# A change to a kernel

A Trainium2 kernel in raw Bass. Each change is traced through the code before it is run; then its result is given, and at the end why.

## The inputs

From the reference program:

~~~python
kernel_name = 'mk_cond_seq_d2_seqx_r8_2ebdb4'
~~~

The reference program's inputs, by name, type and shape:

~~~text
x: float32 [8, 128, 144]
cond_1152: float32 [8, 144]
L0_cond_W_qkv: float32 [144, 432]
L0_cond_b_qkv: float32 [432]
L0_cond_W_proj: float32 [144, 144]
L0_cond_b_proj: float32 [144]
L0_cond_W_fc1: float32 [144, 576]
L0_cond_b_fc1: float32 [576]
L0_cond_W_fc2: float32 [576, 144]
L0_cond_b_fc2: float32 [144]
L0_cond_W_ada: float32 [144, 864]
L0_cond_b_ada: float32 [864]
L1_cond_qkv_w: float32 [144, 432]
L1_cond_qkv_b: float32 [432]
L1_cond_out_w: float32 [144, 144]
L1_cond_out_b: float32 [144]
L1_cond_w1: float32 [144, 576]
L1_cond_b1: float32 [576]
L1_cond_w2: float32 [576, 144]
L1_cond_b2: float32 [144]
L1_cond_ada_w: float32 [144, 864]
L1_cond_ada_b: float32 [864]
~~~

## The kernel

This version passes the check below. Parts that the changes do not touch are left out, as marked.

~~~python
import concourse.bass as bass
from concourse import mybir
from contextlib import ExitStack
def dit_two_blocks(nc, x, cond_t, w_ada, w_qkv, w_proj, w_fc1, w_fc2, marks, out):
    F32 = mybir.dt.float32
    F32R = mybir.dt.float32r
    ALU = mybir.AluOpType
    ACT = mybir.ActivationFunctionType
    AX = mybir.AxisListType
    B, T, C = x.shape
    L = w_qkv.shape[0]
    P = 128
    H = 16
    D = C // H
    R = C - P
    F = w_fc1.shape[2]
    MT = -(-F // P)
    FR = F - (MT - 1) * P
    HP = P // 4
    G = H // 4
    GB = 4
    NG = B // GB
    BANK = 512
    HALF = H * T // 2
    ODD = D + 1
    EPS = 1e-6
    SCALE = 1.0 / 3.0
    ADA = 6 * C
    AC = ADA // 4
    LO_R, HI_R, ONES, LO_A = C, C + R, C + 2 * R, 2 * P
    MAX_HI, MAX_LO = 3 * D, 3 * D + 1
    ctx = ExitStack()
    with ctx:
        def sb(name, shape, dt=F32):
            return ctx.enter_context(nc.sbuf_tensor(name, shape, dt))
        def sem(name):
            return ctx.enter_context(nc.semaphore(name))
        X = sb("X", [P, B, C])
# ... lines 39 to 69 left out
        HS = sb("HS", [P, 2, 3 * P], F32R)
        HT = sb("HT", [P, 3, T], F32R)
        HTM = sb("HTM", [P, NG, 3, GB * T], F32R)
        QK = sb("QK", [P, 3, 2 * (H * HP + 3 * D)], F32R)
        V = sb("V", [P, 4, H * HP])
        KT = sb("KT", [P, 3, G * T], F32R)
# ... lines 76 to 79 left out
        OT = sb("OT", [P, 2 * T])
# ... lines 81 to 86 left out
        GE = sb("GE", [P, NG, MT, GB * T])
        S1 = ctx.enter_context(nc.psum_tensor("S1", [P, 2 * BANK], F32))
        S2 = ctx.enter_context(nc.psum_tensor("S2", [P, 2 * BANK], F32))
        b4, b5, b6, b7 = (ctx.enter_context(nc.psum_tensor(f"bank{i}", [P, BANK], F32)) for i in (4, 5, 6, 7))
        fc1_bank = [S1[:, 0:BANK], S1[:, BANK:], S2[:, 0:BANK], S2[:, BANK:]]
        ada_bank = [fc1_bank[0], b4]
        first_mods_bank = [b6, b7, b4]
        ada_dram = nc.dram_tensor("ada_scratch", (L, HP, ADA), F32, kind="Internal").ap()
        x_in = [sem("x_first_in"), sem("x_second_in"), sem("x_rest_in")]
# ... lines 96 to 118 left out
        silu_e = sem("silu_e")
        silu_done = sem("silu_done")
        ident_ready = sem("ident_ready")
        ada_mm = sem("ada_mm")
        ada_ready = sem("ada_ready")
        masked = sem("masked")
        wq_hi = sem("wq_hi")
        wq_ready = sem("wq_ready")
        w1_hi = sem("w1_hi")
        w1_ready = sem("w1_ready")
        stats_done = sem("stats_done")
        scaled = sem("scaled")
        rstd_done = sem("rstd_done")
        h_ready = sem("h_ready")
        hs_hi = sem("hs_hi")
        hs_lo = sem("hs_lo")
        t1_done = sem("t1_done")
        ht_evac = sem("ht_evac")
        qkv_done = sem("qkv_done")
        split_done = sem("split_done")
        lo_done = sem("lo_done")
        tk_done = sem("tk_done")
        tq_done = sem("tq_done")
        kt_evac = sem("kt_evac")
        q1_evac = sem("q1_evac")
        s1_done = [sem("s1a_done"), sem("s1b_done")]
        max_done = [sem("maxa_done"), sem("maxb_done")]
        nm_done = sem("nm_done")
        t3_done = sem("t3_done")
        q2_evac = sem("q2_evac")
        s2_done = [sem("s2a_done"), sem("s2b_done")]
        exp_done = [sem("expa_done"), sem("expb_done")]
        pv_done = [sem("pva_done"), sem("pvb_done")]
        ot_evac = sem("ot_evac")
        t4_done = sem("t4_done")
        norm_done = sem("norm_done")
        t5_done = sem("t5_done")
        o_evac = sem("o_evac")
        proj_done = sem("proj_done")
        mul_done = sem("mul_done")
        x1_done = sem("x1_done")
# ... lines 160 to 164 left out
        def fc2_bank(l, b):
            return b7 if l == L - 1 and b % 2 else b4
        def ht_bank(q):
            return fc1_bank[3] if q == 1 else b5
        def s1_bank(b, half):
            return S2 if b == 0 and half == 1 else S1
        def heads(ap):
            return ap.rearrange("p (h r) -> p h r", r=HP)
        def plane(n, k):
            return QK[:, n % 3, k * (H * HP + 2 * D):k * (H * HP + 2 * D) + H * HP]
        def both(n, q_at, k_at, columns):
            step = H * HP + 2 * D + k_at - q_at
            pair = QK[:, n % 3, q_at:q_at + 2 * step].rearrange("p (k c) -> p k c", k=2)[:, :, 0:H * HP]
            return pair.rearrange("p k (h r) -> p k h r", r=HP)[:, :, :, 0:columns]
        def by_row(ap):
            return ap.rearrange("p (g j r) -> p j g r", r=HP, g=G)
        FIRST, LAST = -3, B + 1
        def norms(i):
            if i < B - 4:
                return [i + 3]
            return {B - 4: [B - 1, B], B: [i + 4, i + 5], B + 1: [i + 5]}.get(i, [i + 4])
        def split_norms(i):
            return (norms(i), []) if i == B else (norms(i)[0:1], norms(i)[1:])
        FIRST_NORMS = 3
        def k_on_scalar(b):
            return b > GB
        def transposes(i):
            return norms(i - 1) if i > FIRST else []
        block = ctx.enter_context(nc.Block())
        @block.sync
        def _(sp):
            def load(to, frm, s):
                sp.dma_start(to, frm).then_inc(s, 16)
            def load_split(raw, w, l, n, s):
                load(raw[:, 0, 0:n], w[l, 0:P, :], s)
                load(raw[0:w.shape[1] - P, 1, 0:n], w[l, P:, :], s)
            def load_ada(l, half):
                cols = slice(half * 3 * C, (half + 1) * 3 * C)
                load(wada[:, l, 0, cols], w_ada[l, 0:P, cols], wada_in[2 * l + half])
            def store_ada(l):
                sp.wait_ge(ada_ready, l + 1)
                load(ada_dram[l, :, :].rearrange("b (g c) -> g b c", g=4), ada[:, l, :], ada_out[l])
            def load_mods(mod, l, b0, b1, half, s):
                load(mod[:, b0:b1, :],
                     ada_dram[l, b0:b1, half * 3 * C:(half + 1) * 3 * C].partition_broadcast(P), s)
            def load_qkv(l):
                if l > 0:
                    sp.wait_ge(wq_ready, l)
                    sp.wait_ge(wq_rest_ready, 1)
                load_split(raw_q, w_qkv, l, 3 * C, raw_q_in)
            def load_proj(l):
                if l > 0:
                    sp.wait_ge(proj_done, B * l)
                else:
                    sp.wait_ge(wp_cleared, 1)
                load(wp[:, 0, :], w_proj[l, 0:P, :], wp_in)
                load(wp[0:R + 1, 1, :], w_proj[l, P:C + 1, :], wp_in)
            def load_fc1(l):
                if l > 0:
                    sp.wait_ge(w1_ready, l)
                load_split(raw_1, w_fc1, l, F, raw_1_in)
            def load_fc2(l):
                if l > 0:
                    sp.wait_ge(fc2_done, B * l)
                load(w2[:, 0:MT - 1, :], w_fc2[l, 0:(MT - 1) * P, :].rearrange("(m p) c -> p m c", p=P), w2_in)
                load(w2[0:FR + 1, MT - 1, :], w_fc2[l, (MT - 1) * P:F + 1, :], w2_in)
            def load_mod1(l):
                sp.wait_ge(ada_out[l], 16)
                if l > 0:
                    sp.wait_ge(mul_done, B * (l - 1) + GB)
                for k, (b0, b1) in enumerate(((0, 2), (2, 4), (4, B))):
                    if l > 0 and b1 == B:
                        sp.wait_ge(mul_done, B * l)
                    load_mods(MOD1, l, b0, b1, 0, mod1_in[k])
            def load_mod2(l, pair):
                if l > 0 and pair == 0:
                    sp.wait_ge(mul2_done, B * l)
                load_mods(MOD2, l, 2 * pair, 2 * pair + 2, 1, mod2_in[pair])
# ... lines 243 to 261 left out
            for l in range(L):
                for b in range(B):
                    sp.wait_ge(kt_evac, B * l + b + 1)
                    if b == 2:
                        load_fc2(l)
# ... lines 267 to 279 left out
        def _(pool):
            steps, masks = [0], [0]
            def link(ins):
                steps[0] += 1
                ins.then_inc(pool_step, 1)
                pool.wait_ge(pool_step, steps[0])
            def low_weights(l, part, raw, w, n, hi, ready, first=0, end=None):
                pieces = [slice(c, min(c + P, n)) for c in range(0, n, P)][first:end]
                if part == 0:
                    pool.wait_ge(hi, 2 * l + 1)
                    for c in pieces:
                        last = nc.gpsimd.tensor_scalar(split_lo[:, c], split_hi[:, c].bitcast(F32), low_row, 1.0,
                                                       ALU.mult, ALU.mult)
                    last.then_inc(masked, 1)
                elif part == 1:
                    masks[0] += 1
                    pool.wait_ge(masked, masks[0])
                    for c in pieces:
                        nc.gpsimd.tensor_tensor(w[:, 2, c], raw[:, 1, c], split_lo[:, c], ALU.subtract)
                else:
                    pool.wait_ge(hi, 2 * l + 2)
                    for c in pieces:
                        last = nc.gpsimd.tensor_tensor(w[:, 1, c], raw[:, 0, c], w[:, 0, c].bitcast(F32), ALU.subtract)
                    if end is None:
                        last.then_inc(ready, 1)
            def low_weights_first():
                n = 3 * C
                pool.wait_ge(wq_hi, 1)
                for c in range(0, n, C):
                    last = nc.gpsimd.tensor_tensor(wq[:, 1, c:c + C], raw_q[:, 0, c:c + C], wq[:, 0, c:c + C].bitcast(F32),
                                                   ALU.subtract)
                last.then_inc(wq_ready, 1)
            def inv_std(q):
                pool.wait_ge(stats_done, q + 1)
                link(nc.gpsimd.tensor_scalar(veps[:, q % 2:q % 2 + 1], mv[:, q % 2, 1:2], 1.0, EPS, ALU.mult, ALU.add))
                nc.gpsimd.tensor_tensor(rstd[:, q % 2:q % 2 + 1], veps[:, q % 2:q % 2 + 1], mhalf[:],
                                        ALU.pow).then_inc(rstd_done, 1)
            def modulate(q, l, b):
                k = slice(q % 2, q % 2 + 1)
                pool.wait_ge(rstd_done, q + 1)
                link(nc.gpsimd.tensor_scalar(shift0[:, k], mv[:, q % 2, 0:1], rstd[:, k], -1.0, ALU.mult, ALU.mult))
                link(nc.gpsimd.tensor_scalar(h1[:], X[:, b, :], rstd[:, k], shift0[:, k], ALU.mult, ALU.add))
                pool.wait_ge(mod1_in[min(b // 2, 2)], 16 * (l + 1))
                link(nc.gpsimd.tensor_tensor(h2[:], h1[:], MOD1[:, b, C:2 * C], ALU.mult))
                nc.gpsimd.tensor_tensor(hf[:, q % 2, :], h2[:], MOD1[:, b, 0:C], ALU.add).then_inc(h_ready, 1)
            def low_part(q):
                hs, h = HS[:, q % 2, :], hf[:, q % 2, :]
                pool.wait_ge(hs_hi, q + 1)
                nc.gpsimd.tensor_tensor(hs[:, LO_A:LO_A + P], h[:, 0:P], hs[:, 0:P].bitcast(F32), ALU.subtract)
                nc.gpsimd.tensor_tensor(hs[:, LO_R:LO_R + R], h[:, P:C], hs[:, P:C].bitcast(F32), ALU.subtract)
                nc.gpsimd.tensor_copy(hs[:, HI_R:HI_R + R], hs[:, P:C].bitcast(F32)).then_inc(hs_lo, 1)
            def add_residual(n, b):
                pool.wait_ge(mul_done, n + 1)
                nc.gpsimd.tensor_tensor(X[:, b, :], X[:, b, :], tmp[:, n % 2, :], ALU.add).then_inc(x1_done, 1)
            def slot(l, i):
                q0, n = 2 * B * l, B * l + i
                for q in norms(i):
                    inv_std(q0 + q)
                for q in norms(i):
                    if q < B:
                        modulate(q0 + q, l, q)
                for q in norms(i):
                    low_part(q0 + q)
                if 0 <= i - 2 < B:
                    add_residual(n - 2, i - 2)
                if 6 <= i < 9 and l + 1 < L:
                    low_weights(l + 1, i - 6, raw_q, wq, 3 * C, wq_hi, wq_ready)
                if l == 0 and i == 1:
                    low_weights(0, 2, raw_1, w1[:, 0, :, :], MT * P, w1_hi, w1_ready, 0, 3)
                if l == 0 and i == 2:
                    low_weights(0, 2, raw_1, w1[:, 0, :, :], MT * P, w1_hi, w1_ready, 3)
                if l == 0 and i == 3:
                    nc.gpsimd.memset(GE[:, :, MT - 1, :], 1.0).then_inc(pool_cleared, 1)
            nc.gpsimd.memset(mhalf[:], -0.5).then_inc(mhalf_set, 1)
            for l in range(L):
                nc.gpsimd.memset(wada[:, l, 1, :], 0.0).then_inc(wada_cleared, 1)
            link(nc.gpsimd.memset(V[:], 0.0))
            link(nc.gpsimd.memset(o[:], 0.0))
            nc.gpsimd.memset(o[:, C:C + 1], 1.0)
            nc.gpsimd.memset(V[:].rearrange("p a (h r) -> p (a h) r", r=HP)[:, :, D:D + 1], 1.0).then_inc(pool_cleared, 1)
            inv_std(0)
            low_weights_first()
            inv_std(1)
            inv_std(2)
            pool.wait_ge(const_in, 16)
            low_weights(0, 0, raw_1, w1[:, 0, :, :], MT * P, w1_hi, w1_ready)
            low_part(2)
            low_weights(0, 1, raw_1, w1[:, 0, :, :], MT * P, w1_hi, w1_ready)
            slot(0, 0)
            for l in range(L):
                for i in range(1 if l == 0 else 0, LAST + 1):
                    slot(l, i)
                inv_std(2 * B * (l + 1) - 1)
# ... lines 373 to 376 left out
        def _(act):
            def high_weights(part, l, raw, w, n, arrived, hi):
                act.wait_ge(arrived, 32 * (l + 1))
                if part == 0:
                    if hi is w1_hi:
                        act.wait_ge(wq_rest_ready, 1)
                        act.wait_ge(masked, 2 * l)
                    else:
                        act.wait_ge(masked, l)
                    nc.scalar.copy(split_hi[:, 0:n], raw[:, 1, 0:n]).then_inc(hi, 1)
                else:
                    nc.scalar.copy(w[:, 0, 0:n], raw[:, 0, 0:n]).then_inc(hi, 1)
            def high_part(q):
                act.wait_ge(h_ready, q + 1)
                if q >= 2:
                    act.wait_ge(t1_done, q - 1)
                nc.scalar.copy(HS[:, q % 2, 0:C], hf[:, q % 2, :]).then_inc(hs_hi, 1)
            def evac_ht(q, n):
                act.wait_ge(t1_done, q + 1)
                if n > 0:
                    act.wait_ge(qkv_done, n)
                nc.scalar.copy(HT[:].rearrange("p k t -> p (k t)"), ht_bank(q)[:, 0:3 * T]).then_inc(ht_evac, 1)
            def split_qkv(n):
                act.wait_ge(qkv_done, n + 1)
                if n >= 3:
                    act.wait_ge(t3_done, n - 2)
                if n >= 4:
                    act.wait_ge(pv_done[1], n - 3)
                src = b5[:, 0:2 * C].rearrange("p (k h d) -> p k h d", d=D, k=2)
                nc.scalar.copy(both(n, 0, D, 2 * D).rearrange("p k h (s d) -> p k h s d", d=D),
                               src.unsqueeze(3).broadcast_to([P, 2, H, 2, D]))
                nc.scalar.copy(heads(V[:, n % 4, :])[:, :, 0:D],
                               b5[:, 2 * C:3 * C].rearrange("p (h d) -> p h d", d=D)).then_inc(split_done, 1)
            def evac_kt(n):
                act.wait_ge(tk_done, n + 1)
                if n >= 3:
                    act.wait_ge(s2_done[1], n - 2)
                nc.scalar.copy(KT[:, n % 3, :], b6[:]).then_inc(kt_evac, 1)
            def evac_q1(n):
                act.wait_ge(tq_done, n + 1)
                if n >= 2:
                    act.wait_ge(s1_done[1], n - 1)
                nc.scalar.copy(Q1T[:, n % 2, :], b7[:]).then_inc(q1_evac, 1)
            def evac_q2(n):
                act.wait_ge(t3_done, n + 1)
                if n > 0:
                    act.wait_ge(s2_done[1], n)
                nc.scalar.copy(Q2T[:], b6[:]).then_inc(q2_evac, 1)
            def exp_half(n, half):
                act.wait_ge(s2_done[half], n + 1)
                if n > 0:
                    act.wait_ge(pv_done[half], n)
                nc.scalar.activation(Pr[:, half * HALF:(half + 1) * HALF], S2[:], ACT.Exp,
                                     scale=SCALE).then_inc(exp_done[half], 1)
            def evac_ot(n):
                act.wait_ge(pv_done[1], n + 1)
                if n > 0:
                    act.wait_ge(t4_done, n)
                nc.scalar.copy(OT[:], b7[:, 0:2 * T]).then_inc(ot_evac, 1)
            def evac_o(n):
                act.wait_ge(t5_done, n + 1)
                if n > 0:
                    act.wait_ge(proj_done, n)
                nc.scalar.copy(oT[:].rearrange("p k t -> p (k t)"), b4[:, 0:2 * T]).then_inc(o_evac, 1)
            def evac_htm(q, n):
                act.wait_ge(t1_done, q + 1)
                gg, g, c = n // GB, n // GB % NG, n % GB * T
                if gg >= NG:
                    act.wait_ge(fc1_done, MT * (gg - 1))
                nc.scalar.copy(HTM[:, g, :, c:c + T],
                               b5[:, 0:3 * T].rearrange("p (k t) -> p k t", k=3)).then_inc(ht_evac, 1)
            def gelu(gg, g, m):
                act.wait_ge(fc1_done, MT * gg + m + 1)
                if gg >= NG:
                    act.wait_ge(fc2_done, GB * (gg - 1))
                if gg == 0 and m == MT - 1:
                    act.wait_ge(pool_cleared, 2)
                rows = P if m < MT - 1 else FR
                nc.scalar.activation(GE[0:rows, g, m, :], fc1_bank[(MT * g + m) % 4][0:rows, :],
                                     ACT.Gelu_apprx_tanh).then_inc(gelu_done, 1)
            def finish_ada(l):
                act.wait_ge(ada_mm, l + 1)
                nc.scalar.copy(ada[:, l, :], ada_bank[l][:, 0:AC]).then_inc(ada_ready, 1)
            def slot(l, i):
                q0, n0 = 2 * B * l, B * l
                if l == 0 and i == 1:
                    exp_half(n0, 0)
                if 0 <= i + 1 < B and k_on_scalar(i + 1):
                    evac_kt(n0 + i + 1)
                for q in transposes(i)[0:1]:
                    if q < B:
                        evac_ht(q0 + q, n0 + q)
                    else:
                        evac_htm(q0 + q, n0 + q - B)
                if i == LAST:
                    nc.scalar.activation(table[:], mhalf[:], ACT.Gelu_apprx_tanh)
                if 0 <= i + 1 < B:
                    evac_q1(n0 + i + 1)
                if l > 0 and i in (-2, -1):
                    high_weights(i + 2, l, raw_1, w1[:, l, :, :], MT * P, raw_1_in, w1_hi)
                if i in (6, 7) and l + 1 < L:
                    if i == 6:
                        act.wait_ge(qkv_done, n0 + B)
                    high_weights(i - 6, l + 1, raw_q, wq, 3 * C, raw_q_in, wq_hi)
                if 0 <= i - 1 < B and (l > 0 or i > 1):
                    exp_half(n0 + i - 1, 0)
                if 0 <= i + 2 < B:
                    split_qkv(n0 + i + 2)
                if 0 <= i - 2 < B:
                    evac_o(n0 + i - 2)
                for q in split_norms(i)[0]:
                    high_part(q0 + q)
                if l > 0 and i == 0:
                    nc.scalar.activation(table[:], mhalf[:], ACT.Exp)
                if 0 <= i - 1 < B:
                    exp_half(n0 + i - 1, 1)
                if 0 <= i < B:
                    evac_q2(n0 + i)
                for q in transposes(i)[1:]:
                    evac_htm(q0 + q, n0 + q - B)
                if 0 <= i - 1 < B:
                    evac_ot(n0 + i - 1)
                for q in split_norms(i)[1]:
                    high_part(q0 + q)
                if i == LAST:
                    for m in range(3):
                        gelu(NG * l, 0, m)
            nc.scalar.dma_start(cT[:, 0, :], cond_t[0:P, :]).then_inc(cond_in, 16)
            act.wait_ge(cleared, 1)
            nc.scalar.dma_start(cT[0:R, 1, :], cond_t[P:C, :]).then_inc(cond_in, 16)
            act.wait_ge(mhalf_set, 1)
            nc.scalar.activation(table[:], mhalf[:], ACT.Exp)
            nc.scalar.dma_start(consts[:], marks).then_inc(const_in, 16)
            act.wait_ge(cond_in, 32)
            nc.scalar.activation(ce[:], cT[:], ACT.Exp, scale=-1.0).then_inc(silu_e, 1)
            for part in (1, 0):
                high_weights(part, 0, raw_q, wq, 3 * C, raw_q_in, wq_hi)
            act.wait_ge(dve_cleared, 1)
            high_part(0)
            evac_ht(0, 0)
            finish_ada(0)
            high_part(1)
            act.wait_ge(pool_cleared, 1)
            split_qkv(0)
            evac_ht(1, 1)
            high_weights(0, 0, raw_1, w1[:, 0, :, :], MT * P, raw_1_in, w1_hi)
            evac_q1(0)
            high_part(2)
            split_qkv(1)
            high_weights(1, 0, raw_1, w1[:, 0, :, :], MT * P, raw_1_in, w1_hi)
            finish_ada(1)
            evac_kt(1)
            evac_q1(1)
            evac_ht(2, 2)
            evac_q2(0)
            split_qkv(2)
            high_part(3)
            for l in range(L):
                for i in range(1 if l == 0 else 0, LAST + 1):
                    slot(l, i)
                q0, n0 = 2 * B * l + B, B * l
                gelu(NG * l, 0, 3)
                high_part(q0 + B - 1)
                gelu(NG * l, 0, 4)
                evac_htm(q0 + B - 2, n0 + B - 2)
                evac_htm(q0 + B - 1, n0 + B - 1)
                for m in range(MT):
                    gelu(NG * l + 1, 1, m)
# ... lines 545 to 547 left out
        def _(dve):
            steps = [0]
            def link(ins):
                steps[0] += 1
                ins.then_inc(dve_step, 1)
                dve.wait_ge(dve_step, steps[0])
            def norm_stats(q, b):
                if q >= 2:
                    dve.wait_ge(h_ready, q - 1)
                link(nc.vector.bn_stats(bst[:, q % 2, :], X[:, b, :]))
                nc.vector.bn_aggr(mv[:, q % 2, :], bst[:, q % 2, :]).then_inc(stats_done, 1)
            def scale_mlp(q, l, b):
                dve.wait_ge(stats_done, q + 1)
                dve.wait_ge(mod2_in[b // 2], 16 * (l + 1))
                nc.vector.scalar_tensor_tensor(out=h1m[:, q % 2, :], in0=X[:, b, :], scalar=mv[:, q % 2, 0:1],
                                               in1=MOD2[:, b, C:2 * C],
                                               op0=ALU.subtract, op1=ALU.mult).then_inc(scaled, 1)
            def shift_mlp(q, l, b):
                dve.wait_ge(scaled, B * l + b + 1)
                dve.wait_ge(rstd_done, q + 1)
                dve.wait_ge(h_ready, q)
                dve.wait_ge(hs_lo, q - 1)
                nc.vector.scalar_tensor_tensor(out=hf[:, q % 2, :], in0=h1m[:, q % 2, :], scalar=rstd[:, q % 2:q % 2 + 1],
                                               in1=MOD2[:, b, 0:C],
                                               op0=ALU.mult, op1=ALU.add).then_inc(h_ready, 1)
            def scale_first(q):
                k, bank = q % 2, first_mods_bank[q]
                dve.wait_ge(stats_done, q + 1)
                dve.wait_ge(mods_mm, q + 1)
                link(nc.vector.scalar_tensor_tensor(out=h1m[:, k, :], in0=X[:, q, :], scalar=mv[:, k, 0:1],
                                                    in1=bank[:, C:2 * C],
                                                    op0=ALU.subtract, op1=ALU.mult))
# ... lines 580 to 587 left out
            def low_part(q):
                hs, h = HS[:, q % 2, :], hf[:, q % 2, :]
                dve.wait_ge(hs_hi, q + 1)
                dve.wait_ge(hs_lo, q)
                nc.vector.tensor_tensor(hs[:, LO_A:LO_A + P], h[:, 0:P], hs[:, 0:P].bitcast(F32), ALU.subtract)
                nc.vector.tensor_tensor(hs[:, LO_R:LO_R + R], h[:, P:C], hs[:, P:C].bitcast(F32), ALU.subtract)
                nc.vector.tensor_copy(hs[:, HI_R:HI_R + R], hs[:, P:C].bitcast(F32)).then_inc(hs_lo, 1)
            def low_weights_first():
                n = 3 * C
                dve.wait_ge(wq_hi, 2)
                nc.vector.scalar_tensor_tensor(out=wq[:, 2, :], in0=split_hi[:, 0:n].bitcast(F32), scalar=neg_low[:],
                                               in1=raw_q[:, 1, :], op0=ALU.mult, op1=ALU.add).then_inc(wq_rest_ready, 1)
            def low_weights(l, part):
                dve.wait_ge(w1_hi, 2 * l + 1 + part)
                if part == 0:
                    nc.vector.scalar_tensor_tensor(out=w1[:, l, 2, :], in0=split_hi[:].bitcast(F32), scalar=neg_low[:],
                                                   in1=raw_1[:, 1, :], op0=ALU.mult, op1=ALU.add)
                else:
                    nc.vector.tensor_tensor(w1[:, l, 1, :], raw_1[:, 0, :], w1[:, l, 0, :].bitcast(F32),
                                            ALU.subtract).then_inc(w1_ready, 1)
            def low_qk(n):
                dve.wait_ge(split_done, n + 1)
                nc.vector.tensor_tensor(both(n, 2 * D, 0, D),
                                        b5[:, 0:2 * C].rearrange("p (k h d) -> p k h d", d=D, k=2),
                                        both(n, D, D, D).bitcast(F32), ALU.subtract).then_inc(lo_done, 1)
            def evac_kt(n):
                dve.wait_ge(tk_done, n + 1)
                if n >= 3:
                    dve.wait_ge(s2_done[1], n - 2)
                nc.vector.tensor_copy(KT[:, n % 3, :], b6[:]).then_inc(kt_evac, 1)
            def neg_max(b, n, half):
                dve.wait_ge(s1_done[half], n + 1)
                if n >= 2:
                    dve.wait_ge(nm_done, n - 1)
                nc.vector.tensor_reduce(nm[:, n % 2, half * H // 2:(half + 1) * H // 2],
                                        s1_bank(b, half)[:].rearrange("p (h t) -> p h t", t=T), AX.X, ALU.max,
                                        negate=True).then_inc(max_done[half], 1)
            def split_max(n):
                v = by_row(plane(n, 0))
                m = nm[:, n % 2, :].rearrange("p (j g) -> p j g", g=G).unsqueeze(3)
                dve.wait_ge(max_done[1], n + 1)
                link(nc.vector.tensor_copy(v[:, :, :, MAX_HI:MAX_HI + 1], m))
                nc.vector.tensor_tensor(v[:, :, :, MAX_LO:MAX_LO + 1], m, v[:, :, :, MAX_HI:MAX_HI + 1].bitcast(F32),
                                        ALU.subtract).then_inc(nm_done, 1)
            def normalise(n):
                v = b4[:, 0:2 * T].rearrange("p (a r) -> p a r", r=HP)[:, :, 0:2 * ODD].rearrange(
                    "p a (k d) -> p a k d", k=2)
                r = rs[:].rearrange("p (a k) -> p a k", k=2).unsqueeze(3)
                dve.wait_ge(t4_done, n + 1)
                link(nc.vector.reciprocal(r, v[:, :, :, D:D + 1]))
                if n > 0:
                    dve.wait_ge(t5_done, n)
                nc.vector.tensor_tensor(o[:, 0:C].rearrange("p (a k d) -> p a k d", d=D, k=2), v[:, :, :, 0:D],
                                        r.broadcast_to([P, H // 2, 2, D]), ALU.mult).then_inc(norm_done, 1)
            def gate(n, b):
                dve.wait_ge(proj_done, n + 1)
                if n >= 2:
                    dve.wait_ge(x1_done, n - 1)
                nc.vector.tensor_tensor(tmp[:, n % 2, :], b4[:, 2 * T:2 * T + C], MOD1[:, b, 2 * C:3 * C],
                                        ALU.mult).then_inc(mul_done, 1)
            def residual2(l, b):
                n = B * l + b
                dve.wait_ge(fc2_done, n + 1)
                nc.vector.tensor_tensor(tmp2[:, n % 2, :], fc2_bank(l, b)[:, 0:C], MOD2[:, b, 2 * C:3 * C],
                                        ALU.mult).then_inc(mul2_done, 1)
                dve.wait_ge(mul2_done, n + 1)
                nc.vector.tensor_tensor(X[:, b, :], X[:, b, :], tmp2[:, n % 2, :], ALU.add).then_inc(x2_done, 1)
            def stats(l, q):
# ... lines 656 to 658 left out
                elif l == 0:
                    dve.wait_ge(x_in[0 if q == 0 else 1 if q < FIRST_NORMS else 2], 16)
                else:
                    dve.wait_ge(x2_done, n - B + q + 1)
                norm_stats(2 * B * l + q, q % B)
            def slot(l, i):
                q0, n = 2 * B * l, B * l + i
                if l > 0 and i < 0:
                    residual2(l - 1, i + 4)
                if 0 <= i + 1 < B and not k_on_scalar(i + 1) and (l > 0 or i > 1):
                    evac_kt(n + 1)
                if l > 0 and i == 0:
                    neg_max(i, n, 0)
                if l > 0 and i == 1:
                    residual2(l - 1, GB + 2)
                if 0 <= i - 2 < B:
                    normalise(n - 2)
                if 0 <= i < B and (l > 0 or i > 0):
                    neg_max(i, n, 1)
                    if l == 0 and i == 1:
                        evac_kt(n + 1)
                    split_max(n)
                for q in split_norms(i)[0]:
                    if q >= B:
                        scale_mlp(q0 + q, l, q - B)
                        shift_mlp(q0 + q, l, q - B)
                if l > 0 and i == 0:
                    residual2(l - 1, GB)
                if l == 0 and i == 0:
                    neg_max(1, 1, 0)
                if 0 <= i + 2 < B:
                    low_qk(n + 2)
                if 0 <= i and i + 1 < B and (l > 0 or i > 0):
                    neg_max(i + 1, n + 1, 0)
                if l > 0 and i in (0, 1):
                    residual2(l - 1, GB + 2 * i + 1)
                for q in split_norms(i)[1]:
                    scale_mlp(q0 + q, l, q - B)
                    shift_mlp(q0 + q, l, q - B)
                if 0 <= i - 2 < B:
                    gate(n - 2, i - 2)
                for q in norms(i + 1) if i < LAST else [2 * B - 1]:
                    stats(l, q)
                if l > 0 and i in (-2, -1):
                    low_weights(l, i + 2)
# ... lines 704 to 747 left out
            for l in range(L):
# ... lines 749 to 753 left out
                if l + 1 < L:
                    residual2(l, 0)
                    stats(l + 1, 0)
                    for i in range(FIRST, 0):
                        slot(l + 1, i)
                else:
                    for b in range(B):
                        residual2(l, b)
        @block.tensor
        def _(pe):
            def keep_warm(bank, times):
                for _ in range(times):
                    nc.tensor.matmul(bank[:], warm[:], warm[:].unsqueeze(1).broadcast_to([P, BANK // P, P]),
                                     start=True, stop=True)
            def transpose_h(q):
                pe.wait_ge(hs_lo, q + 1)
                for k in range(3):
                    last = nc.tensor.transpose(ht_bank(q)[:, k * T:(k + 1) * T].bitcast(F32R),
                                               HS[:, q % 2, k * P:(k + 1) * P], ident_r[:])
                last.then_inc(t1_done, 1)
            def qkv(l, b, q, n):
                if b == 0:
                    pe.wait_ge(wq_ready, l + 1)
                    pe.wait_ge(wq_rest_ready, 1)
                pe.wait_ge(ht_evac, q + 1)
                pairs = ((0, 0), (0, 1), (1, 2), (2, 0))
                for k, (h, w) in enumerate(pairs):
                    last = nc.tensor.matmul(b5[:, 0:3 * C], HT[:, h, :], wq[:, w, :], start=(k == 0), stop=(k == 3))
                last.then_inc(qkv_done, 1)
            def transpose_k(l, b, n):
                pe.wait_ge(lo_done, n + 1)
                if b >= 2:
                    pe.wait_ge(q2_evac, n - 1)
                if b == 1:
                    pe.wait_ge(kt_evac, n)
                for g in range(G):
                    last = nc.tensor.transpose(b6[:, g * T:(g + 1) * T].bitcast(F32R),
                                               plane(n, 1)[:, g * P:(g + 1) * P], ident_r[:])
                last.then_inc(tk_done, 1)
            def transpose_q(b, n):
                if b >= 3:
                    pe.wait_ge(ot_evac, n - 2)
                elif b > 0:
                    pe.wait_ge(q1_evac, n)
                elif n == 0:
                    pe.wait_ge(h_ready, 2)
                for g in range(G):
                    last = nc.tensor.transpose(b7[:, g * T:(g + 1) * T].bitcast(F32R),
                                               plane(n, 0)[:, g * P:(g + 1) * P], ident_r[:])
                last.then_inc(tq_done, 1)
            def rows_of(half, k, rows=HP):
                return slice(HP * (2 * half + k), HP * (2 * half + k) + rows)
            def max_scores(b, n, half, g):
                for k in range(2):
                    r, c = rows_of(half, k, 3 * D), slice(g * T, (g + 1) * T)
                    last = nc.tensor.matmul(s1_bank(b, half)[:, k * BANK + g * T:k * BANK + (g + 1) * T],
                                            Q1T[r, n % 2, c], KT[r, n % 3, c], start=True, stop=True)
                if g == G - 1:
                    last.then_inc(s1_done[half], 1)
            def exp_scores(n, half, g):
                for k in range(2):
                    r, c = rows_of(half, k), slice(g * T, (g + 1) * T)
                    last = nc.tensor.matmul(S2[:, k * BANK + g * T:k * BANK + (g + 1) * T], KT[r, n % 3, c], Q2T[r, c],
                                            start=True, stop=True)
                if g == G - 1:
                    last.then_inc(s2_done[half], 1)
            def first_scores(n):
                if n == 0:
                    pe.wait_ge(ada_ready, 1)
                else:
                    pe.wait_ge(gelu_done, MT * NG * (n // B))
                    pe.wait_ge(max_done[1], n)
                pe.wait_ge(kt_evac, n + 1)
                pe.wait_ge(q1_evac, n + 1)
                for g in range(G):
                    for half in range(2):
                        max_scores(0, n, half, g)
            def pair_x(i, n):
                if i == 1:
                    pe.wait_ge(max_done[1], n)
                pe.wait_ge(q2_evac, n)
                if n > 1:
                    pe.wait_ge(exp_done[1], n - 1)
                if i < B:
                    pe.wait_ge(max_done[0], n + 1)
                for g in range(G):
                    exp_scores(n - 1, 0, g)
                    if i < B:
                        max_scores(i, n, 1, g)
            def pair_y(i, n):
                if i > 0:
                    pe.wait_ge(exp_done[0], n)
                if i + 1 < B:
                    pe.wait_ge(kt_evac, n + 2)
                    pe.wait_ge(q1_evac, n + 2)
                    pe.wait_ge(max_done[1 if i > 0 else 0], n + 1)
                for g in range(G):
                    if i > 0:
# ... lines 852 to 854 left out
            def transpose_q2(b, n):
                pe.wait_ge(kt_evac, n + 2 if b + 1 < B else n + 1)
                if b >= B - 2:
                    keep_warm(b6, 1)
                pe.wait_ge(nm_done, n + 1)
                for g in range(G):
                    last = nc.tensor.transpose(b6[:, g * T:(g + 1) * T].bitcast(F32R),
                                               plane(n, 0)[:, g * P:(g + 1) * P], ident_r[:])
                last.then_inc(t3_done, 1)
# ... lines 864 to 878 left out
            def transpose_ot(l, b, n):
                pe.wait_ge(ot_evac, n + 1)
                if b > 0:
                    pe.wait_ge(mul_done, n)
                elif l > 0:
                    pe.wait_ge(mul2_done, n)
                else:
                    pe.wait_ge(ada_ready, L)
                for half in range(2):
                    by_half = b4[:, 0:2 * T].rearrange("p (g a r) -> p a g r", a=2, r=HP)
                    last = nc.tensor.transpose(by_half[:, half, :, :], OT[:, half * T:(half + 1) * T], ident)
                last.then_inc(t4_done, 1)
            def transpose_o(n):
                pe.wait_ge(norm_done, n + 1)
                for k in range(2):
                    last = nc.tensor.transpose(b4[:, k * T:(k + 1) * T], o[:, k * P:(k + 1) * P], ident)
                last.then_inc(t5_done, 1)
            def project(l, b, n):
                pe.wait_ge(o_evac, n + 1)
                if b == 0:
                    pe.wait_ge(wp_in, 32 * (l + 1))
                for k in range(2):
                    last = nc.tensor.matmul(b4[:, 2 * T:2 * T + C], oT[:, k, :], wp[:, k, :],
                                            start=(k == 0), stop=(k == 1))
                last.then_inc(proj_done, 1)
            def fc1(l, g, m):
                k = MT * g + m
                if m == 0:
                    pe.wait_ge(ht_evac, 2 * B * l + B + GB * (g + 1))
                    pe.wait_ge(w1_ready, l + 1)
                if k >= 4:
                    pe.wait_ge(gelu_done, MT * NG * l + k - 3)
                elif k == 0:
                    pe.wait_ge(max_done[1], B * (l + 1))
                elif k == 2:
                    pe.wait_ge(exp_done[1], B * (l + 1))
                pairs = ((0, 0), (0, 2), (1, 0), (2, 1))
                for s, (w, h) in enumerate(pairs):
                    last = nc.tensor.matmul(fc1_bank[k % 4], w1[:, l, w, m * P:(m + 1) * P], HTM[:, g, h, :],
                                            start=(s == 0), stop=(s == 3))
                last.then_inc(fc1_done, 1)
            def fc2(l, b, n):
                g = b // GB
                if b == 0:
                    pe.wait_ge(w2_in, 32 * (l + 1))
                    pe.wait_ge(mul_done, n + B)
                elif l < L - 1:
                    pe.wait_ge(mul2_done, n)
                elif b >= 2:
                    pe.wait_ge(mul2_done, n - 1)
                c = (b % GB) * T
                for m in range(MT):
                    if b % GB == 0:
                        pe.wait_ge(gelu_done, MT * (NG * l + g) + m + 1)
                    rows = P if m < MT - 1 else FR + 1
                    last = nc.tensor.matmul(fc2_bank(l, b)[:, 0:C], GE[0:rows, g, m, c:c + T], w2[0:rows, m, :],
                                            start=(m == 0), stop=(m == MT - 1))
                last.then_inc(fc2_done, 1)
            def first_mods(b):
# ... lines 938 to 940 left out
                for k in range(2):
                    last = nc.tensor.matmul(first_mods_bank[b][:, 0:2 * C], cs[:, k, b:b + 1].broadcast_to([P, P]),
                                            wada[:, 0, k, 0:2 * C], start=(k == 0), stop=(k == 1))
                last.then_inc(mods_mm, 1)
            def ada_columns(l):
                for half in range(2):
                    pe.wait_ge(wada_in[2 * l + half], 16)
                pe.wait_ge(wada_rest_in[l], 16)
                for k in range(2):
                    for g in range(4):
                        last = nc.tensor.matmul(ada_bank[l][HP * g:HP * (g + 1), 0:AC], cs[:, k, :],
                                                wada[:, l, k, AC * g:AC * (g + 1)],
                                                start=(k == 0), stop=(k == 1))
                last.then_inc(ada_mm, 1)
            def slot(l, i):
                q0, n = 2 * B * l, B * l + i
                if l == 0 and i == 1:
                    pair_x(i, n)
                if 0 <= i + 1 < B:
                    transpose_k(l, i + 1, n + 1)
                for q in transposes(i)[0:1]:
                    if 1 <= q <= B:
                        pe.wait_ge(lo_done, n - i + q)
                    elif q > 0 or l > 0:
                        pe.wait_ge(ht_evac, q0 + q)
                    transpose_h(q0 + q)
                if 0 <= i + 1 < B:
                    transpose_q(i + 1, n + 1)
                if l > 0 and i in (-2, -1):
                    fc1(l - 1, 1, i + 4)
                if l > 0 and i == 1:
                    fc2(l - 1, GB + 2, n - 1 - B + GB + 2)
                if l > 0 and i == 0:
                    first_scores(n)
                if i <= 0 and 0 <= i + 2 < B:
                    qkv(l, i + 2, q0 + i + 2, n + 2)
                if l > 0 and i == 0:
                    fc2(l - 1, GB, n - B + GB)
                if i == B:
                    pair_x(i, n)
                if i == LAST:
                    fc1(l, 0, 2)
                if 0 <= i - 2 < B:
                    transpose_ot(l, i - 2, n - 2)
                if 0 < i < B and (l > 0 or i > 1):
                    pair_x(i, n)
                if i == B:
                    fc1(l, 0, 0)
                if i > 0 and 0 <= i + 2 < B:
                    qkv(l, i + 2, q0 + i + 2, n + 2)
                if B - 2 <= i < B:
                    pe.wait_ge(ht_evac, q0 + i + 4)
                    keep_warm(b5, 2)
                if 0 <= i - 2 < B:
                    transpose_o(n - 2)
                if 0 <= i <= B:
                    pair_y(i, n)
                if 0 <= i < B:
                    transpose_q2(i, n)
                if l > 0 and i in (0, 1):
                    fc2(l - 1, GB + 2 * i + 1, n - i - B + GB + 2 * i + 1)
                if i >= B:
                    fc1(l, 0, 1 if i == B else 3)
                if 0 <= i - 2 < B:
                    project(l, i - 2, n - 2)
                for q in transposes(i)[1:]:
                    pe.wait_ge(lo_done, n - i + B)
                    pe.wait_ge(ht_evac, q0 + q)
                    transpose_h(q0 + q)
                if 0 <= i - 1 < B:
                    for half in range(2):
                        values(i - 1, n - 1, half)
            pe.wait_ge(warm_ready, 1)
            spare = fc1_bank[2]
            keep_warm(spare, 8)
            pe.wait_ge(silu_done, 1)
            first_mods(0)
            first_mods(1)
            keep_warm(spare, 3)
            pe.wait_ge(ident_ready, 1)
            transpose_h(0)
            ada_columns(0)
            qkv(0, 0, 0, 0)
            first_mods(2)
            transpose_h(1)
            keep_warm(spare, 2)
            transpose_k(0, 0, 0)
            transpose_q(0, 0)
            pe.wait_ge(lo_done, 1)
            qkv(0, 1, 1, 1)
            first_scores(0)
            pe.wait_ge(h_ready, 3)
            ada_columns(1)
            keep_warm(b6, 3)
            transpose_k(0, 1, 1)
            transpose_q(1, 1)
            pe.wait_ge(lo_done, 2)
            transpose_h(2)
            pe.wait_ge(kt_evac, 2)
            keep_warm(b6, 2)
            transpose_q2(0, 0)
            pair_y(0, 0)
            qkv(0, 2, 2, 2)
            pe.wait_ge(ada_ready, L)
            keep_warm(b4, 3)
            for l in range(L):
                for i in range(1 if l == 0 else 0, LAST + 1):
                    slot(l, i)
                q0, n0 = 2 * B * l, B * l
                pe.wait_ge(ht_evac, q0 + 2 * B - 2)
                transpose_h(q0 + 2 * B - 2)
                fc1(l, 0, 4)
                fc2(l, 0, n0)
                pe.wait_ge(ht_evac, q0 + 2 * B - 1)
                transpose_h(q0 + 2 * B - 1)
                fc2(l, 1, n0 + 1)
                fc1(l, 1, 0)
                fc2(l, 2, n0 + 2)
                fc1(l, 1, 1)
                if l + 1 < L:
                    slot(l + 1, -2)
                    fc2(l, 3, n0 + 3)
                    slot(l + 1, -1)
                    fc1(l, 1, 4)
                else:
                    fc2(l, 3, n0 + 3)
                    for m in range(2, MT):
                        fc1(l, 1, m)
            for b in range(GB, B):
                fc2(L - 1, b, B * (L - 1) + b)
def kernel(**inputs):
    import numpy as np
# ... lines 1073 to 1075 left out
    def by_layer(names, rows):
        return np.stack([np.concatenate(rows(np.asarray(inputs[w]), np.asarray(inputs[b])[None, :])) for w, b in names])
    def plain(w, b):
        return [w, b]
    def stacked(w, b):
        return [w, w[128:], w[128:], b, b]
    x = np.ascontiguousarray(inputs["x"])
    channels = x.shape[2]
# ... lines 1084 to 1086 left out
    def with_ones(w, b):
        return [w, b, ones]
    rest = x.shape[2] - 128
    marks = np.zeros((128, 129), np.float32)
# ... lines 1091 to 1104 left out
    aps = {k: nc.dram_tensor(f"in_{k}", a.shape, mb.dt.from_np(a.dtype), kind="ExternalInput").ap()
           for k, a in arrays.items()}
    out = nc.dram_tensor("out_x", x.shape, mb.dt.from_np(x.dtype), kind="ExternalOutput").ap()
    dit_two_blocks(nc, *aps.values(), out)
    r = run(nc, [{f"in_{k}": a for k, a in arrays.items()}], core_ids=[0])
    return r.results[0]["out_x"]
~~~

## The check

Each version is built for the chip and then run in the instruction-level simulator with its race detector on. The run must end, and the outputs must be finite and agree with the reference within bounds. A version can fail by a data race, a semaphore race, a deadlock, NaN or inf, wrong values, a read of memory that it has not written, or a refusal by the build. The simulator fills memory that was never written with NaN and refuses most reads of bytes that still belong to an earlier tile.

## Change 1, to the kernel above

~~~diff
--- before.py
+++ after.py
@@ -136,6 +136,7 @@
         ht_evac = sem("ht_evac")
         qkv_done = sem("qkv_done")
         split_done = sem("split_done")
+        cast_done = sem("cast_done")
         lo_done = sem("lo_done")
         tk_done = sem("tk_done")
         tq_done = sem("tq_done")
@@ -185,9 +186,11 @@
             return {B - 4: [B - 1, B], B: [i + 4, i + 5], B + 1: [i + 5]}.get(i, [i + 4])
         def split_norms(i):
             return (norms(i), []) if i == B else (norms(i)[0:1], norms(i)[1:])
+        def late_transposes(i):
+            return transposes(i) if B - 2 <= i < B else []
         FIRST_NORMS = 3
         def k_on_scalar(b):
-            return b > GB
+            return GB < b < B - 1
         def transposes(i):
             return norms(i - 1) if i > FIRST else []
         block = ctx.enter_context(nc.Block())
@@ -335,7 +338,6 @@
                 q0, n = 2 * B * l, B * l + i
                 for q in norms(i):
                     inv_std(q0 + q)
-                for q in norms(i):
                     if q < B:
                         modulate(q0 + q, l, q)
                 for q in norms(i):
@@ -348,7 +350,7 @@
                     low_weights(0, 2, raw_1, w1[:, 0, :, :], MT * P, w1_hi, w1_ready, 0, 3)
                 if l == 0 and i == 2:
                     low_weights(0, 2, raw_1, w1[:, 0, :, :], MT * P, w1_hi, w1_ready, 3)
-                if l == 0 and i == 3:
+                if l == 0 and i == 5:
                     nc.gpsimd.memset(GE[:, :, MT - 1, :], 1.0).then_inc(pool_cleared, 1)
             nc.gpsimd.memset(mhalf[:], -0.5).then_inc(mhalf_set, 1)
             for l in range(L):
@@ -398,13 +400,17 @@
                 nc.scalar.copy(HT[:].rearrange("p k t -> p (k t)"), ht_bank(q)[:, 0:3 * T]).then_inc(ht_evac, 1)
             def split_qkv(n):
                 act.wait_ge(qkv_done, n + 1)
+                cast_qk(n)
+                copy_v(n)
+            def cast_qk(n):
                 if n >= 3:
                     act.wait_ge(t3_done, n - 2)
                 if n >= 4:
                     act.wait_ge(pv_done[1], n - 3)
                 src = b5[:, 0:2 * C].rearrange("p (k h d) -> p k h d", d=D, k=2)
                 nc.scalar.copy(both(n, 0, D, 2 * D).rearrange("p k h (s d) -> p k h s d", d=D),
-                               src.unsqueeze(3).broadcast_to([P, 2, H, 2, D]))
+                               src.unsqueeze(3).broadcast_to([P, 2, H, 2, D])).then_inc(cast_done, 1)
+            def copy_v(n):
                 nc.scalar.copy(heads(V[:, n % 4, :])[:, :, 0:D],
                                b5[:, 2 * C:3 * C].rearrange("p (h d) -> p h d", d=D)).then_inc(split_done, 1)
             def evac_kt(n):
@@ -463,7 +469,7 @@
                     exp_half(n0, 0)
                 if 0 <= i + 1 < B and k_on_scalar(i + 1):
                     evac_kt(n0 + i + 1)
-                for q in transposes(i)[0:1]:
+                for q in transposes(i)[0:1] if not late_transposes(i) else []:
                     if q < B:
                         evac_ht(q0 + q, n0 + q)
                     else:
@@ -480,23 +486,29 @@
                     high_weights(i - 6, l + 1, raw_q, wq, 3 * C, raw_q_in, wq_hi)
                 if 0 <= i - 1 < B and (l > 0 or i > 1):
                     exp_half(n0 + i - 1, 0)
+                for q in late_transposes(i):
+                    evac_htm(q0 + q, n0 + q - B)
                 if 0 <= i + 2 < B:
                     split_qkv(n0 + i + 2)
                 if 0 <= i - 2 < B:
                     evac_o(n0 + i - 2)
-                for q in split_norms(i)[0]:
-                    high_part(q0 + q)
+                if i < B - 4:
+                    for q in norms(i):
+                        high_part(q0 + q)
                 if l > 0 and i == 0:
                     nc.scalar.activation(table[:], mhalf[:], ACT.Exp)
                 if 0 <= i - 1 < B:
                     exp_half(n0 + i - 1, 1)
+                if i == B - 4 or i >= B - 1:
+                    for q in split_norms(i)[0]:
+                        high_part(q0 + q)
                 if 0 <= i < B:
                     evac_q2(n0 + i)
                 for q in transposes(i)[1:]:
                     evac_htm(q0 + q, n0 + q - B)
                 if 0 <= i - 1 < B:
                     evac_ot(n0 + i - 1)
-                for q in split_norms(i)[1]:
+                for q in split_norms(i)[1] if i == B - 4 else norms(i) if B - 4 < i < B - 1 else []:
                     high_part(q0 + q)
                 if i == LAST:
                     for m in range(3):
@@ -517,8 +529,11 @@
             finish_ada(0)
             high_part(1)
             act.wait_ge(pool_cleared, 1)
-            split_qkv(0)
+            act.wait_ge(qkv_done, 1)
+            cast_qk(0)
             evac_ht(1, 1)
+            act.wait_ge(lo_done, 1)
+            copy_v(0)
             high_weights(0, 0, raw_1, w1[:, 0, :, :], MT * P, raw_1_in, w1_hi)
             evac_q1(0)
             high_part(2)
@@ -606,7 +621,7 @@
                     nc.vector.tensor_tensor(w1[:, l, 1, :], raw_1[:, 0, :], w1[:, l, 0, :].bitcast(F32),
                                             ALU.subtract).then_inc(w1_ready, 1)
             def low_qk(n):
-                dve.wait_ge(split_done, n + 1)
+                dve.wait_ge(cast_done if n == 0 else split_done, n + 1)
                 nc.vector.tensor_tensor(both(n, 2 * D, 0, D),
                                         b5[:, 0:2 * C].rearrange("p (k h d) -> p k h d", d=D, k=2),
                                         both(n, D, D, D).bitcast(F32), ALU.subtract).then_inc(lo_done, 1)
@@ -958,7 +973,7 @@
                     pair_x(i, n)
                 if 0 <= i + 1 < B:
                     transpose_k(l, i + 1, n + 1)
-                for q in transposes(i)[0:1]:
+                for q in transposes(i)[0:1] if not late_transposes(i) else []:
                     if 1 <= q <= B:
                         pe.wait_ge(lo_done, n - i + q)
                     elif q > 0 or l > 0:
@@ -978,19 +993,22 @@
                     fc2(l - 1, GB, n - B + GB)
                 if i == B:
                     pair_x(i, n)
+                if 0 <= i - 2 < B:
+                    transpose_ot(l, i - 2, n - 2)
                 if i == LAST:
                     fc1(l, 0, 2)
-                if 0 <= i - 2 < B:
-                    transpose_ot(l, i - 2, n - 2)
                 if 0 < i < B and (l > 0 or i > 1):
                     pair_x(i, n)
                 if i == B:
                     fc1(l, 0, 0)
                 if i > 0 and 0 <= i + 2 < B:
                     qkv(l, i + 2, q0 + i + 2, n + 2)
+                for q in late_transposes(i):
+                    pe.wait_ge(ht_evac, q0 + q)
+                    transpose_h(q0 + q)
                 if B - 2 <= i < B:
-                    pe.wait_ge(ht_evac, q0 + i + 4)
-                    keep_warm(b5, 2)
+                    pe.wait_ge(kt_evac, min(n + 2, n - i + B))
+                    keep_warm(b6, 2)
                 if 0 <= i - 2 < B:
                     transpose_o(n - 2)
                 if 0 <= i <= B:
@@ -1027,6 +1045,7 @@
             transpose_k(0, 0, 0)
             transpose_q(0, 0)
             pe.wait_ge(lo_done, 1)
+            pe.wait_ge(split_done, 1)
             qkv(0, 1, 1, 1)
             first_scores(0)
             pe.wait_ge(h_ready, 3)
@@ -1047,9 +1066,9 @@
                 for i in range(1 if l == 0 else 0, LAST + 1):
                     slot(l, i)
                 q0, n0 = 2 * B * l, B * l
+                fc1(l, 0, 4)
                 pe.wait_ge(ht_evac, q0 + 2 * B - 2)
                 transpose_h(q0 + 2 * B - 2)
-                fc1(l, 0, 4)
                 fc2(l, 0, n0)
                 pe.wait_ge(ht_evac, q0 + 2 * B - 1)
                 transpose_h(q0 + 2 * B - 1)
~~~

### Trace

1. The diff in order, facts only.
- New semaphore `cast_done`.
- `late_transposes(i)` returns `transposes(i)` for the two slots before B.
- `k_on_scalar` drops b = B-1, moving one KT evacuation (bank b6, `kt_evac`) to Vector.
- Pool: `inv_std` and `modulate` share one loop; the GE memset moves from slot 3 to slot 5.
- Scalar: `split_qkv` becomes `cast_qk` plus `copy_v`; `evac_htm` moves later in late slots; `high_part` moves in slots 4 and up; the prologue interleaves `cast_qk(0)`, `evac_ht(1, 1)`, a `lo_done` wait and `copy_v(0)`.
- Vector: `low_qk(0)` waits on `cast_done`.
- PE: late `transpose_h` moves after `pair_x`; `transpose_ot` goes before `fc1(l, 0, 2)`; `keep_warm(b5, 2)` becomes `keep_warm(b6, 2)` behind `kt_evac`; a `split_done` wait is added; `fc1(l, 0, 4)` moves before `transpose_h(q0 + 2 * B - 2)`.

2. Sizes. L = 2 follows from `ada_bank` and the code's form. B = 8 fits GB = 4 and the `norms` dictionary. Then `norms` gives 0..6 in slots -3..3, [7, 8] in slot 4, 9, 10, 11 in slots 5 to 7, [12, 13] in slot 8, [14] in slot 9. `transposes` is that shifted by one, so the late ones are q = 9 in slot 6 and q = 10 in slot 7. Each list there has one entry, so `transposes(i)[1:]` repeats nothing. `late_transposes` calls `transposes`, defined below it, but only at run time. One more semaphore is far from an obvious limit.

3. `kt_evac` has two incrementing engines. Scalar now does b = 5, 6 and Vector b = 7. Can the increment for 7 overtake that for 6? Vector waits `tk_done` 8. PE issues `transpose_k` for 7 in slot 6, after `transpose_q2(5)` waited `kt_evac` n+2 = 7. The increments are ordered. KT slot 7 % 3 = 1 held b = 4, and `s2_done[1]` >= 5 guards it. Layer 1 adds 8 to each count. `evac_kt` in Vector slot 6 is selected by `not k_on_scalar(7)`, so exactly one engine does it.

4. Pool slot 4 becomes inv_std(7), modulate(7), inv_std(8), then both low parts. modulate(7) uses column 1, inv_std(8) writes column 0, last read by modulate(6), whose later links completed on `pool_step`. stats(8) needs `h_ready` 7, given by modulate(6) in slot 3, so no loop arises. For slot 8 both q are at least B, so the order is unchanged.

5. GE memset: the first gelu on m = MT-1 waits `pool_cleared` 2, and fc2's row FR is covered through `gelu_done`. Pool reaches slot 5 before it needs anything of slot 9. Closed.

6. Prologue. Scalar: `qkv_done` 1, cast of QK with `cast_done` 1, evac_ht(1, 1), wait `lo_done` 1, copy_v(0).
- Vector's low_qk(0) reads the high columns of QK that the cast wrote, and its increment sits on the cast itself. It also reads b5. Does Scalar read b5 at the same time? evac_ht(1, 1) reads `fc1_bank[3]`, another bank, and copy_v(0) comes after `lo_done` 1. The bank collision stated in the Trainium skill's PSUM page is avoided.
- Next write of b5: `qkv(0, 1, 1, 1)` after `lo_done` 1 and the new `split_done` 1. copy_v(0) is complete by then. `transpose_h(1)` goes to `fc1_bank[3]`, not b5.
- V's ones and zeros: `pool_cleared` 1 is still waited on before.

7. Can that prologue hang? evac_ht(1, 1) needs `transpose_h(1)`, which follows qkv(0) on PE and needs `hs_lo` 2, with high_part(1) already issued. `first_mods` and part of the Vector prologue are left out; nothing printed there needs copy_v(0). low_qk(0) needs only the cast, issued earlier than its former condition. `transpose_k(0, 0, 0)` waits `lo_done` 1, which no longer depends on copy_v. PE's `split_done` 1 depends on `lo_done` 1 and `ht_evac` 2, both before. For n >= 1, low_qk still waits `split_done` n+1, after the cast on Scalar's in-order queue.

8. `high_part` coverage. Slots below 4 use `norms`; slot 4 gives 7, then 8 at the end; slots 5 and 6 give 9 and 10 at the end; slots 7, 8, 9 give 11, [12, 13], 14. Each appears once in rising order, so `hs_hi` counts hold. The guard `t1_done` q-1 keeps HS[q % 2] free.

9. Deadlock through the later high_part(9)? It now follows evac_ot(4), which needs values(4) at the end of PE slot 5. PE slot 5 needs at most `hs_lo` 9, from low_part(8), whose high part was in Scalar slot 4. Pool's low_part(9) then delays add_residual(3), `x1_done` 4, first asked for by a printed line in gate(5), Vector slot 7. `stats` is partly left out. shift_mlp(10) in slot 6 needs `hs_lo` 9, available. The wait chain moves forward. For q = 11, shift_mlp(11) needs `hs_lo` 10; for 12 and 13 `hs_lo` 11 and 12, all from earlier slots.

10. Late slot 6 on both sides. PE: transpose_k(7), transpose_q(7), transpose_ot(4), pair_x(6), transpose_h(9), warm, transpose_o(4), pair_y(6). Scalar: evac_q1(7), exp_half(5, 0), evac_htm(9), evac_o(4), exp_half(5, 1). pair_x(6) feeds exp_half(5, 0), transpose_h(9) feeds evac_htm(9), transpose_o(4) feeds evac_o(4): matching orders. b5 before transpose_h(9): its own `ht_evac` 9 means q = 8 was evacuated, and transpose_h(8) had waited for all eight `lo_done`. Slot 7: `ht_evac` 10, same shape. Slot 8 q = 11 waits `ht_evac` 11, so the removed wait beside the b5 warm-up is not missed.

11. Warm matmuls on b6. Slot 6: last content is transpose_k(7), read by Vector; `kt_evac` min(8, 8) closes it. Could q2 of b = 5 still be read? transpose_k(7) waited `q2_evac` 6. Slot 7: last content is transpose_q2(6); pair_x(7) waited `q2_evac` 7 before the warm matmuls, and `kt_evac` min(9, 8) = 8 is reachable. Is `kt_evac` 8 reachable in slot 6? Vector must finish slot 5: neg_max(6, 0) from pair_y(5), gate(3) from project(3), all in PE slot 5, and then `s2_done[1]` 5 from pair_y(5). Reachable.

12. Slot 9 and the tail. transpose_ot(7) waits `ot_evac` 8 and `mul_done` 7, both from slot 8 work; fc1 m = 2 depends on neither side of it. fc1 m = 4 has k = 4, waits `gelu_done` 1, issued at Scalar slot 9's end, and rewrites bank 0, already read. Scalar then wants fc1_done 4, high_part(15) with `t1_done` 14 (q = 13, slot 9), and fc1_done 5: no need of transpose_h(14). Layer 1 shifts gelu counts by 10.

13. Weighing. No printed line leaves an access unordered or a wait unreachable. The riskiest new access is copy_v(0) reading b5 late, closed by `act.wait_ge(lo_done, 1)` against Vector and `pe.wait_ge(split_done, 1)` against PE; second is `keep_warm(b6, 2)`, closed by `kt_evac` and the `q2_evac` wait in pair_x. The values computed are unchanged. The remaining doubt is the left-out Vector prologue and `stats`. The forecast is a pass.

Verdict before the run: it passes the check (chance of passing: 88 in 100).

### Result

The version passed the check. It also gave the right result on a Trainium2 chip.

## Why change 1 passed

A near version failed with a data race:

~~~text
PsumBankConflict: PSUM bank conflict (core 0): Activation READ(bank5) and the earlier DVE READ(bank5) both use PSUM bank 5, partitions 0-31, and nothing orders them: the earlier instruction is DVE instruction #39 and engine Activation is only synchronized with DVE instructions through #38.
Prior Instruction I-1292 : DVE TensorTensor wait:S[cast_done]>=1 out=[dt.float32r@QK_set+18:[[3234, 128], [32, 32], [1, 9]]] in=[dt.float32@bank5_set:[[512, 128], [1, 288]], dt.float32@QK_set+9:[[3234, 128], [530, 2], [32, 16], [1, 9]]] op=AluOpType.subtract  update:S[lo_done]++1
[cut]
~~~

From that version to this one:

~~~diff
--- before.py
+++ after.py
@@ -533,4 +533,5 @@
             cast_qk(0)
             evac_ht(1, 1)
+            act.wait_ge(lo_done, 1)
             copy_v(0)
             high_weights(0, 0, raw_1, w1[:, 0, :, :], MT * P, raw_1_in, w1_hi)
~~~

The easiest place to break is the prologue split of `split_qkv(0)`. `low_qk(0)` now waits on `cast_done`, so Vector may read b5 before Scalar's `copy_v(0)` has read the same bank. Before the change `low_qk` waited on `split_done`, which the V copy itself raised, so the two reads could not meet.

Here `act.wait_ge(lo_done, 1)` before `copy_v(0)` restores the order the other way round, because `lo_done` is raised by the Vector subtraction itself. The near version lacks only that line. Its message names the earlier DVE read, TensorTensor I-1292, with `wait:S[cast_done]>=1` and `update:S[lo_done]++1`, and an Activation read of bank5. The Activation instruction is cut; it is likely `copy_v(0)`, which reads `b5[:, 2 * C:3 * C]`.

The DVE read covers columns 0 to 287, so the columns would be disjoint, yet the bank and the partitions are shared. The rule is the checker's, by the message, and the Trainium skill's PSUM page agrees: two engines on one bank and quadrant collide, two reads included. On the far side `pe.wait_ge(split_done, 1)` holds `qkv(0, 1, 1, 1)` until the V copy is done. The near version on a chip: not run.

The trace in hindsight. The forecast was right. Step 6 decided it: it asked whether Scalar and Vector read b5 at once, and closed this with `lo_done` 1, the very line whose absence fails the near version. Step 7 rightly found no cycle, since `low_qk(0)` needs only the cast.

Step 11 rests partly on a guess: that `pair_y(5)` raises `s2_done[1]` to 5 and feeds `neg_max(6, 0)` lies in left-out lines. Steps 7 and 9 leave open the unseen Vector prologue and `stats`; the pass settles these doubts for the simulator, and the correct chip run agrees.

To carry over. When a copy out of a PSUM bank is split so that another engine may start after the first part, check that the remaining part is ordered against that engine's access to the same bank, even if both only read and their columns differ. Check also that the next matmul into the bank waits for the remaining part.
